# A change to a kernel

A Trainium2 kernel in raw Bass. Each change is traced through the code before it is run; then its result is given, and at the end why.

## The inputs

From the reference program:

~~~python
kernel_name = 'mk_prb_d2_jaxref_r8_5e99e5'
~~~

The reference program's inputs, by name, type and shape:

~~~text
L0_attn_x: float32 [8, 1024, 128]
L0_attn_g1: float32 [128]
L0_attn_b1: float32 [128]
L0_attn_Wqkv_a: float32 [128, 384]
L0_attn_bqkv_a: float32 [384]
L0_attn_Wp_a: float32 [128, 128]
L0_attn_bp_a: float32 [128]
L0_attn_Wqkv_s: float32 [128, 384]
L0_attn_bqkv_s: float32 [384]
L0_attn_Wo_s: float32 [128, 128]
L0_attn_bo_s: float32 [128]
L0_attn_Wo: float32 [128, 128]
L0_attn_bo: float32 [128]
L0_attn_gm: float32 [128]
L0_attn_bm: float32 [128]
L0_attn_W1: float32 [128, 512]
L0_attn_b1m: float32 [512]
L0_attn_W2: float32 [512, 128]
L0_attn_b2m: float32 [128]
L0_ffn_router_w: float32 [128, 8]
L0_ffn_router_b: float32 [8]
L0_ffn_w1: float32 [8, 128, 256]
L0_ffn_b1: float32 [8, 256]
L0_ffn_w2: float32 [8, 256, 128]
L0_ffn_b2: float32 [8, 128]
L1_attn_Wg_w: float32 [128, 128]
L1_attn_Wg_b: float32 [128]
L1_attn_Wr_w: float32 [128, 128]
L1_attn_Wr_b: float32 [128]
L1_attn_Wk_w: float32 [128, 128]
L1_attn_Wk_b: float32 [128]
L1_attn_Wv_w: float32 [128, 128]
L1_attn_Wv_b: float32 [128]
L1_attn_Wo_w: float32 [128, 128]
L1_attn_Wo_b: float32 [128]
L1_attn_mg: float32 [128]
L1_attn_mr: float32 [128]
L1_attn_mk: float32 [128]
L1_attn_mv: float32 [128]
L1_attn_w: float32 [16, 8]
L1_attn_u: float32 [16, 8]
L1_ffn_router_w: float32 [8, 128]
L1_ffn_w1: float32 [8, 128, 512]
L1_ffn_w2: float32 [8, 512, 128]
~~~

## The kernel

This version passes the check below. Parts that the changes do not touch are left out, as marked.

~~~python
from contextlib import ExitStack
import concourse.bass as bass
from concourse import mybir
ALU = mybir.AluOpType
ACT = mybir.ActivationFunctionType
F32 = mybir.dt.float32
BF16 = mybir.dt.bfloat16
U32 = mybir.dt.uint32
I32 = mybir.dt.int32
AX_X = mybir.AxisListType.X
P = 128
GT = 4
GC = GT * P
# ... lines 14 to 18 left out
def build(nc, I, out):
# ... lines 20 to 44 left out
    with ExitStack() as ctx:
        def sb(name, shape, dt=F32):
            return ctx.enter_context(nc.sbuf_tensor(name, shape, dt))
        def sem(name):
            return ctx.enter_context(nc.semaphore(name))
# ... lines 50 to 63 left out
        identb = sb("identb", [P, P], BF16)
# ... lines 65 to 135 left out
        wraw = [carve(3 * D) for _ in range(2)]
        braw = [carve(3 * D) for _ in range(2)]
# ... lines 138 to 147 left out
        XN = [carve(GT, P) for _ in range(4)]
        XH = carve(GT, P)
        X1 = [carve(GT, P) for _ in range(2)]
# ... lines 151 to 156 left out
        QF = [carve(GC) for _ in range(3)]
# ... lines 158 to 160 left out
        KST = [carve(GT, P) for _ in range(3)]
        PB = [carve(2, 2, P) for _ in range(4)]
        AB = [carve(4, P) for _ in range(2)]
# ... lines 164 to 187 left out
        GB = [carve(2, GT, P) for _ in range(2)]
        GL = [big[3][:, i * 2 * GC:(i + 1) * 2 * GC].rearrange("p (k j f) -> p k j f", k=2, j=GT) for i in range(4)]
        XB = DF.rearrange("p q (a t) -> p (q a) t", t=P)
        XTm = [carve(P) for _ in range(2)]
        HM = [carve(GC) for _ in range(2)]
        WBU = [carve(GC) for _ in range(2)]
        WBD = [carve(GC) for _ in range(2)]
        YB = [carve(2, P) for _ in range(2)]
# ... lines 196 to 207 left out
        ytab = [carve(2 * TILES).bitcast(U32).rearrange("p (k t) -> p k t", k=2) for _ in range(2)]
        used[0] = L + 4 + 2 * GC
        fx = [carve(GC) for _ in range(2)]
        HS = [carve(4, GC) for _ in range(2)]
# ... lines 212 to 216 left out
        psY = ctx.enter_context(nc.psum_tensor("psY", [P, GC], F32))
# ... lines 218 to 540 left out
        def tables(dve, layer, bank):
# ... lines 542 to 574 left out
            for e in range(1, EX):
                step(V.scalar_tensor_tensor(out=ytmp, in0=dt[layer][:, :, :], scalar=float(e * REG),
                                            in1=gap[:, e - 1:e].unsqueeze(2).to_broadcast([P, 2, TILES]), op0=ALU.is_ge, op1=ALU.mult))
# ... lines 578 to 846 left out
        def mixer_dve(dve):
# ... lines 848 to 867 left out
            def router_start(b):
                dve.wait_ge(S.logit_turn, 2 * b + 2 + START)
                route_start(dve, S.rt1, S.logits1, b + 1 + START, b, psY[:, 0:2 * GT * EX].rearrange("p (a b) -> p a b", b=EX), 1)
# ... lines 871 to 878 left out
            def project(n, q):
# ... lines 880 to 884 left out
                V.tensor_tensor_scan(ACC[:, q, :], l1w[:, 3:4].to_broadcast([P, GC]), KV, 0.0 if q == 0 else ACC[:, 0, GC - 1:GC],
# ... lines 886 to 906 left out
            def batch(b, follows, more):
# ... lines 908 to 928 left out
                destinations(dve, 1, b, psY[:, 160:160 + 2 * GT * EX], S.dread)
# ... lines 930 to 935 left out
            tables(dve, 1, psY)
            add(2 * B - 2)
            add(2 * B - 1)
        def mixer_pe(pe):
# ... lines 940 to 947 left out
            def router(n, q, b):
# ... lines 949 to 951 left out
                for j in range(GT):
                    c = 1 + q * GC + j * P
                    m = T.matmul(psY[:, (q * GT + j) * EX:(q * GT + j + 1) * EX], xT[:, c:c + P], rw1[:, :], start=True, stop=True)
# ... lines 955 to 984 left out
            def batch(b, follows, more):
# ... lines 986 to 998 left out
                rank_of(pe, 1, b, psY[:, 160:160 + 2 * GT * EX]).then_inc(S.rank[1], 1)
# ... lines 1000 to 1005 left out
            totals(pe, 1, psY)
# ... lines 1007 to 1033 left out
        def dve_rest(dve):
            dve.wait_ge(S.tabi, 3 + START)
            tables(dve, 0, psY)
# ... lines 1037 to 1041 left out
        def pe_rest(pe):
            totals(pe, 0, psY)
# ... lines 1044 to 1055 left out
        def _(sp):
# ... lines 1057 to 1160 left out
        def _(pool):
            V = nc.gpsimd
            done = 0
            zero = [(ident[:, :], 0.0), (identb[:, :], 0.0), (keep[:, :, :], BIG), (mown[:, :], 0.0), (tri[:, :], 1.0),
# ... lines 1165 to 1192 left out
            picks = [(ident[:, :], ALU.not_equal, 1.0, 0, [[-1, P]], 1), (identb[:, :], ALU.not_equal, 1.0, 0, [[-1, P]], 1),
# ... lines 1194 to 1226 left out
            def prefill(n):
# ... lines 1228 to 1230 left out
                V.tensor_tensor(X1[n % 2], XN[n % 4], bcb[:, :].unsqueeze(1).to_broadcast([P, GT, D]), ALU.add).then_inc(S.x0, 1)
# ... lines 1232 to 1355 left out
        def _(act):
# ... lines 1357 to 1364 left out
            V.activation(rw1[:, :], psY[:, 0:EX], ACT.Copy).then_inc(S.actset, 1)
            V.activation(bfm[:, :], psY[:, 16:20], ACT.Copy).then_inc(S.actset, 1)
# ... lines 1367 to 1478 left out
        def route_start(eng, steps, read, read_at, n, logits, layer):
# ... lines 1480 to 1483 left out
            V.tensor_tensor(lg_, logits, rb[:, layer, :].unsqueeze(1).to_broadcast([P, tiles, EX]), ALU.add).then_inc(read, 1)
# ... lines 1485 to 1487 left out
            V.tensor_tensor(lg_, lg_, mx_.unsqueeze(2).to_broadcast([P, tiles, EX]), ALU.subtract).then_inc(steps, 1)
        def route_sum(eng, steps, exps, n, layer):
# ... lines 1490 to 1498 left out
            V.tensor_tensor(lg_, lg_, mx_.unsqueeze(2).to_broadcast([P, tiles, EX]), ALU.mult).then_inc(steps, 1)
# ... lines 1500 to 1509 left out
        def route_pick(eng, steps, n, layer):
# ... lines 1511 to 1517 left out
            for k in range(2):
                V.tensor_tensor(both[:, k], iot[:, :].unsqueeze(1).to_broadcast([P, tiles, EX]),
                                idf[:, 0:tiles, k].unsqueeze(2).to_broadcast([P, tiles, EX]), ALU.is_equal).then_inc(steps, 1)
            eng.wait_ge(steps, base + 8 + 2 * tiles)
            V.tensor_tensor(osum[:, 0:tiles, :], both[:, 0], both[:, 1], ALU.add).then_inc(steps, 1)
        def route_weights(eng, steps, n, layer):
# ... lines 1524 to 1533 left out
            V.tensor_tensor(wk[layer][:, n * tiles:(n + 1) * tiles, :], t8[:, 0:tiles, 0:2],
                            mx_.unsqueeze(2).to_broadcast([P, tiles, 2]), ALU.mult).then_inc(steps, 1)
# ... lines 1536 to 1541 left out
        def _(dve):
# ... lines 1543 to 1556 left out
            V.tensor_tensor(bc_row[0:1, :], psY[0:1, 32:32 + D], bo_row[0:1, :], ALU.add).then_inc(S.dveset, 1)
# ... lines 1558 to 1582 left out
            def causal(t, i):
                src = bank("a", t, i)
                dve.wait_ge(S.ol, 4 * t + i - 1 + START)
                V.tensor_tensor(AB[i % 2], src.rearrange("p (b c) -> p b c", c=P), tri[:, :].unsqueeze(1).to_broadcast([P, 4, P]), ALU.mult)\
                    .then_inc(S.dfree, 1)
            def select(t, q):
                w = PB[q % 4]
                dve.wait_ge(S.afree, aturn["s", t, q] + 1 + START)
                if first(t):
                    w = w.rearrange("p a b c -> p (a b c)")[:, 0:2 * P].rearrange("p (a c) -> p a c", a=2)
                    V.tensor_tensor(w, w, keep[:, 1, :].unsqueeze(1).to_broadcast([P, 2, P]), ALU.min).then_inc(S.seld, 1)
                else:
                    w = w.rearrange("p a b c -> p a (b c)")
                    V.tensor_tensor(w, w, keep[:, :, :].rearrange("p b c -> p (b c)").unsqueeze(1).to_broadcast([P, 2, 2 * P]), ALU.min)\
# ... lines 1597 to 1639 left out
            def state(t):
                dve.wait_ge(S.state, state_of(t) + START)
                dve.wait_ge(S.ol, 4 * (t - 1) + START)
                V.tensor_tensor(SB[t % 2][:, :, 0:E + 1], psY[:, 0:H * (E + 1)].rearrange("p (h e) -> p h e", h=H),
                                bd[:, :].unsqueeze(2).to_broadcast([P, H, E + 1]), ALU.mult).then_inc(S.sb, 1)
            def attended_softmax(u):
# ... lines 1646 to 1649 left out
                V.tensor_tensor(h_e(ATM[:, 0, :]), heads[:, :, 0:E], rec[:, 0, :].unsqueeze(2).to_broadcast([P, H, E]),
                                ALU.mult).then_inc(S.at, 1)
            def attended_linear(u):
# ... lines 1653 to 1657 left out
                V.tensor_tensor(h_e(ATM[:, 1, :]), heads[:, :, 0:E], rec[:, 1, :].unsqueeze(2).to_broadcast([P, H, E]),
# ... lines 1659 to 1706 left out
                            attended_softmax(t - 1)
                        if g > 0 and at == (1, 5):
                            hidden_aggregate(g - 1)
                        if attends(g) and q == 7 and not first(t + 1):
                            state(t + 1)
                        if preps(g):
                            if at == (0, 0):
                                norm_stats(n, 0)
                                norm_stats(n, 1)
                            if at == (0, 1):
                                norm_stats(n, 2)
                                norm_stats(n, 3)
                            if at == (0, 2):
                                norm_aggregate(n)
                            if at == (0, 5):
                                norm_apply(n, 0)
                                norm_apply(n, 1)
                            if at == (0, 6):
                                norm_apply(n, 2)
                                norm_apply(n, 3)
                            if at == (1, 2):
                                router(n)
                            if at == (1, 3):
                                residue(n, 0)
                            if at == (1, 4):
                                residue(n, 1)
                            if at == (1, 5):
                                linear(n, 0)
                            if at == (1, 6):
                                linear(n, 1)
                            if at >= (1, 7) and at <= (2, 2):
                                values(n, 8 * j + q - 15)
                            if at == (2, 0):
                                route_sum(dve, S.rt0, S.rt0_exp, n, 0)
                            if at == (2, 3):
                                route_top(dve, S.rt0, n, 0)
                            if at == (2, 4):
                                route_pick(dve, S.rt0, n, 0)
                            if at == (2, 5):
                                linear_sum(n)
                            if at == (2, 7):
                                route_weights(dve, S.rt0, n, 0)
                            if at == (3, 0):
                                dispatch(n)
                        if maxes(g) and at == (3, 3):
                            max_rows(g + 1)
            dve_rest(dve)
        @block.tensor
        def _(pe):
            T = nc.tensor
            pe.wait_ge(S.loaded, n_load[0])
            pe.wait_ge(S.consts, N_CONSTS)
            for i in range(8):
                m = T.transpose(ring[i // 4][:, 0, :].rearrange("p (a b) -> p a b", a=GT)[:, i % 4, :], wsq[:, i, :], ident[:, :])
            m.then_inc(S.wT, 1)
            T.transpose(psY[:, 0:EX], rw1r[:, :], ident[0:EX, 0:EX])
            pe.wait_ge(S.bperm, 4)
            for i in range(4):
                T.matmul(psY[:, 16 + i:17 + i], btmp[0:1, i, :], ones_row[0:1, 0:1], start=True, stop=True)
            pe.wait_ge(S.wTc, 3)
            pe.wait_ge(S.bsum, 1)
            T.matmul(psY[0:1, 32:32 + D], bcol[:, 2:3], wsq[:, 2, :], start=True, stop=True)
            T.matmul(psT[:, 0, :], wsqA[:, 0, :], wsq[:, 2, :], start=True, stop=True)
            T.matmul(psT[:, 1, :], wsqA[:, 1, :], wsq[:, 2, :], start=True, stop=True).then_inc(S.wmixed, 1)
            pe.wait_ge(S.actset, 5)
            pe.wait_ge(S.dveset, 19)
            T.matmul(psT[:, 3, :], ones_row[:, :], bc_row[0:1, :], start=True, stop=True).then_inc(S.bcast, 1)
            T.transpose(psY[:, 0:EX], rw1r[:, :], ident[0:EX, 0:EX]).then_inc(S.setup, 1)
            pe.wait_ge(S.setup, SETUP)
            def tile(j):
                return slice(j * P, (j + 1) * P)
            def dbank(*key):
                pe.wait_ge(S.dfree, dturn[key] - 1 + START)
                return ring[0][:, dturn[key] % 2, :]
            def abank(*key):
                pe.wait_ge(S.afree, aturn[key] - 1 + START)
                return ring[1][:, aturn[key] % 2, :]
            def scores(t, q):
                g, j = divmod(t, GT)
                qs, ks = QS[g % 3], KS[g % 3]
                if j == 0 and q == 0:
                    pe.wait_ge(S.mrow, 48 * (g + 1) + START)
                bank = abank("s", t, q)
                for b in range(2):
                    hd = 2 * q + b
                    query = qs[0:QKM, hd, tile(j)]
                    own = ks[0:QKM, hd, tile(j)]
                    if first(t):
                        m = T.matmul(bank[:, tile(b)], own, query, start=True, stop=True)
                    else:
                        before = ks[0:QKM, hd, tile(j - 1)] if j > 0 else KS[(g - 1) % 3][0:QKM, hd, tile(GT - 1)]
                        T.matmul(bank[:, tile(2 * b)], before, query, start=True, stop=True)
                        m = T.matmul(bank[:, tile(2 * b + 1)], own, query, start=True, stop=True)
                m.then_inc(S.aturn, 1)
            def maxima(t, k):
                g, j = divmod(t, GT)
                qs, ks = QS[g % 3], KS[g % 3]
                if j == 0 and k == 0:
                    pe.wait_ge(S.stack[0][g % 2], 144 * (g // 2 + 1) + START)
                bank = dbank("m", t, k)
                hs = max_heads(t, k)
                if first(t):
                    T.matmul(bank.rearrange("p (h c) -> p h c", c=P), identb[:, :], mown[:, :].unsqueeze(1).to_broadcast([P, 4, P]),
                             start=True, stop=True)
                    for i, hd in enumerate(hs):
                        m = T.matmul(bank[:, tile(i)], qs[0:QK, hd, tile(j)], ks[0:QK, hd, tile(j)], start=False, stop=True,
                                     skip_group_check=True)
                else:
                    w = P + 32
                    edges = bank[:, 0:w * len(hs)].rearrange("p (h a b) -> p h a b", a=5, b=32)[:, :, 0:5:4, :]
                    T.matmul(edges, identb[:, :], medge[:, :, :].unsqueeze(1).to_broadcast([P, len(hs), 2, 32]), start=True, stop=True,
                             skip_group_check=True)
                    for i, hd in enumerate(hs):
                        for r in range(4):
                            c = 32 * r
                            query = qs[0:QK, hd, j * P + c:j * P + c + 32]
                            o = bank[c:c + 32, i * w:(i + 1) * w]
                            if j > 0:
                                m = T.matmul(o, query, ks[0:QK, hd, (j - 1) * P + c:(j - 1) * P + c + w], start=False, stop=True,
                                             skip_group_check=True)
                            else:
                                T.matmul(o[:, 0:P - c], query, KS[(g - 1) % 3][0:QK, hd, GC - P + c:GC], start=False, stop=True,
                                         skip_group_check=True)
                                m = T.matmul(o[:, P - c:w], query, ks[0:QK, hd, 0:c + 32], start=False, stop=True,
                                             skip_group_check=True)
                m.then_inc(S.dturn, 1)
            def products(t, i):
                g, j = divmod(t, GT)
                if j == 0 and i == 0:
                    pe.wait_ge(S.stack[1][g % 2], 144 * (g // 2 + 1) + START)
                bank = dbank("a", t, i)
                for k in range(4):
                    hd = 4 * i + k
                    m = T.matmul(bank[:, tile(k)], KS[g % 3][LR:LR + QK, hd, tile(j)], QS[g % 3][LR:LR + QK, hd, tile(j)],
                                 start=True, stop=True)
                m.then_inc(S.dturn, 1)
            def attended(t, p):
                g, j = divmod(t, GT)
                pe.wait_ge(S.selp, 4 * t + p + 1 + START)
                pe.wait_ge(S.seld, 4 * t + p + 1 + START)
                pe.wait_ge(S.oas, t + START)
                for a in range(4):
                    hd = 4 * p + a
                    w = PB[(2 * p + a // 2) % 4].rearrange("p a b c -> p (a b c)")
                    before = VA[g % 3][:, j - 1, hd, :] if j > 0 else VA[(g - 1) % 3][:, GT - 1, hd, :]
                    own = VA[g % 3][:, j, hd, :]
                    blocks = [own] if first(t) else [before, own]
                    for n, v in enumerate(blocks):
                        c = len(blocks) * (a % 2) + n
                        m = T.matmul(psA[32 * a:32 * a + E + 1, p, :], v, w[:, tile(c)], start=(n == 0), stop=(n == len(blocks) - 1),
                                     skip_group_check=True)
                m.then_inc(S.pv, 1)
            def linear(t, i):
                g, j = divmod(t, GT)
                pe.wait_ge(S.dfree, dturn["a", t, i] + 1 + START)
                pe.wait_ge(S.ols, t + START)
                if i == 0 and not first(t):
                    pe.wait_ge(S.sb, state_of(t) + START)
                    for k in range(4):
                        T.matmul(psL[:, k, :], SB[t % 2][:, 4 * k:4 * k + 4, :].rearrange("p h e -> p (h e)"), QF[g % 3][:, tile(j)],
                                 start=(k == 0), stop=True, skip_group_check=True)
                for a in range(4):
                    m = T.matmul(psL[32 * a:32 * a + E + 1, i, :], VL[g % 3][:, j, 4 * i + a, :], AB[i % 2][:, a, :],
                                 start=first(t), stop=True, skip_group_check=True)
                m.then_inc(S.ol, 1)
            def state(t):
                g, j = divmod(t, GT)
                pe.wait_ge(S.kst, g + 1 + START)
                pe.wait_ge(S.sb, state_of(t) + START)
                T.matmul(psY[:, 0:H * (E + 1)], KST[g % 3][:, j, :], VL[g % 3][:, j, :, :].rearrange("p h e -> p (h e)"),
                         start=first(t), stop=True, skip_group_check=True).then_inc(S.state, 1)
            def turn_softmax(u):
                pe.wait_ge(S.oas, u + 1 + START)
                pe.wait_ge(S.x1, u + START)
                pe.wait_ge(S.hT, (u + 1) // GT - 1 + ((u + 1) % GT > 1) + START)
                for a in range(4):
                    m = T.transpose(psT[:, a, :], OAs[:, a, :], ident[:, :])
                m.then_inc(S.t1, 1)
            def turn_linear(u):
                pe.wait_ge(S.ols, u + 1 + START)
                pe.wait_ge(S.at, u + 1 + START)
                for a in range(4):
                    m = T.transpose(psT[:, a, :], OLs[:, a, :], ident[:, :])
                m.then_inc(S.t2, 1)
            def turn_mixed(u):
                pe.wait_ge(S.lt, u + 1 + START)
                for a in range(2):
                    m = T.transpose(psT[:, a, :], ATM[:, a, :], ident[:, :])
                m.then_inc(S.y, 1)
            def mixed(u):
                pe.wait_ge(S.ast, u + 1 + START)
                T.matmul(psT[:, 2, :], AST[:, 0, :], wmix[:, 0, :], start=True, stop=False)
                T.matmul(psT[:, 2, :], AST[:, 1, :], wmix[:, 1, :], start=False, stop=True).then_inc(S.mix, 1)
            def hidden_turn(n):
                pe.wait_ge(S.hn, 4 * n + 4 + START)
                pe.wait_ge(S.x1, min(GT * (n + 1) + 1, TILES) + START)
                for j in range(GT):
                    m = T.transpose(psT[:, j, :], X1[n % 2][:, j, :], ident[:, :])
                m.then_inc(S.hT_turn, 1)
            def features(n, k):
                bank = abank("p", n, k)
                pe.wait_ge(S.lnp, 12 * n + 12 + START)
                if k == 1:
                    pe.wait_ge(S.xh, 4 * n + 4 + START)
                for j in range(GT):
                    m = T.transpose(bank[:, tile(j)], (XN[n % 4], XH)[k][:, j, :], ident[:, :])
                m.then_inc(S.aturn, 1)
            def logits(n):
                bank = dbank("p", n, 0)
                pe.wait_ge(S.afree, aturn["p", n, 0] + 1 + START)
                for j in range(GT):
                    m = T.matmul(bank[:, j * EX:(j + 1) * EX], xnT[:, tile(j)], rw0[:, :], start=True, stop=True)
                m.then_inc(S.dturn, 1)
            def queries_keys(n, i):
                bank = dbank("p", n, 1 + i)
                pe.wait_ge(S.afree, aturn["p", n, 1] + 1 + START)
                T.matmul(bank, wfm[:, i, :], xhT, start=True, stop=True).then_inc(S.dturn, 1)
            def token_major(n, j):
                bank = dbank("p", n, 5 + j)
                T.matmul(bank[:, 0:3 * D], xhT[:, tile(j)], wtm[:, :, :].rearrange("p a b -> p (a b)"), start=True, stop=True)\
                    .then_inc(S.dturn, 1)
            def ranks(n):
                bank = dbank("r", n)
                rank_of(pe, 0, n, bank[:, 0:GT * EX]).then_inc(S.dturn, 1)
            def minus_rows(n):
                bank = abank("m", n)
                pe.wait_ge(S.mparts, 4 * n + 4 + START)
                for j in range(GT):
                    m = T.transpose(bank.bitcast(BF16)[0:3 * H, tile(j)], MS[:, j, :], identb[:, :])
                m.then_inc(S.aturn, 1)
            for g in PERIODS:
                n = g + 2
                for j in range(GT):
                    t = GT * g + j
                    for q in range(8):
                        at = j, q
                        if attends(g):
                            scores(t, q)
                        if max_turn(g, j, q):
                            maxima(*max_turn(g, j, q))
                        if attends(g) and q % 2 == 0:
                            products(t, q // 2)
                        if attends(g) and q in (4, 6):
                            attended(t, q // 2 - 2)
                        if attends(g) and q in (3, 5, 7):
                            linear(t, q // 2 - 1)
                        if 0 <= t - 1 < TILES:
                            if q == 0:
                                attended(t - 1, 2)
                            if q == 1:
                                linear(t - 1, 3)
                            if q == 2:
                                attended(t - 1, 3)
                        if g > 0 and at == (2, 4):
                            hidden_turn(g - 1)
                        if 0 <= t - 1 < TILES:
                            if q == 5:
                                turn_softmax(t - 1)
                            if q == 7:
                                turn_linear(t - 1)
                        if 0 <= t - 2 < TILES:
                            if q == 1:
                                turn_mixed(t - 2)
                            if q == 2:
                                mixed(t - 2)
                        if attends(g) and q == 6 and not first(t + 1):
                            state(t)
                        if preps(g):
                            if at == (0, 7):
                                features(n, 0)
                            if at == (1, 1):
                                features(n, 1)
                            if at == (1, 2):
                                logits(n)
                            if at >= (1, 3) and at <= (1, 6):
                                queries_keys(n, q - 3)
                            if at >= (1, 7) and at <= (2, 2):
                                token_major(n, 8 * j + q - 15)
                            if at == (3, 0):
                                ranks(n)
                        if maxes(g) and at == (3, 5):
                            minus_rows(g + 1)
            pe_rest(pe)
_OUTS = [((8, 1024, 128), 'float32')]
def kernel(**inputs):
    import numpy as _np
    import concourse.bacc as _bacc
    from concourse import mybir as _mybir
    from concourse.bass_utils import run_bass_kernel_spmd as _run
    nc = _bacc.Bacc("TRN2", target_bir_lowering=False, num_devices=1)
    arrays, I = {}, {}
    for name in inputs:
        a = _np.ascontiguousarray(inputs[name])
        arrays[f"in_{name}_dram"] = a
        I[name] = nc.dram_tensor(f"in_{name}_dram", a.shape, _mybir.dt.from_np(a.dtype), kind="ExternalInput").ap()
    shape, dtype = _OUTS[0]
    out = nc.dram_tensor("out_0_dram", shape, _mybir.dt.from_np(_np.dtype(dtype)), kind="ExternalOutput").ap()
    build(nc, I, out)
    r = _run(nc, [arrays], core_ids=[0])
    return r.results[0]["out_0_dram"]
~~~

## The check

Each version is built for the chip and then run in the instruction-level simulator with its race detector on. The run must end, and the outputs must be finite and agree with the reference within bounds. A version can fail by a data race, a semaphore race, a deadlock, NaN or inf, wrong values, a read of memory that it has not written, or a refusal by the build. The simulator fills memory that was never written with NaN and refuses most reads of bytes that still belong to an earlier tile. The race detector takes semaphore waits and drains, with what follows from them, as order. Queue order serves between TensorE's matmuls and transposes, except in the row-tile case below; on another engine it does not order a compute instruction's write after an earlier compute instruction's read, whatever the distance. It also counts as data races, when nothing orders them, two engines on one PSUM bank and 32-partition quadrant, reads included; two matmuls from different row tiles of one tiling mode into one bank and quadrant; and two Pool instructions in which different Q7 cores both read or both write the same 16 partitions, the cores being counted from each operand's start partition. A wait on an engine's compute instruction covers its earlier compute instructions. Most reads of SBUF or PSUM bytes last written under another tensor's name are refused, padding included.

## Change 1, to the kernel above

~~~diff
--- before.py
+++ after.py
@@ -1798,6 +1798,10 @@
                         T.matmul(bank[:, tile(2 * b)], before, query, start=True, stop=True)
                         m = T.matmul(bank[:, tile(2 * b + 1)], own, query, start=True, stop=True)
                 m.then_inc(S.aturn, 1)
+            def keep_clock():
+                for _ in range(2):
+                    T.matmul(psY[:, GC - 2 * P:GC], identb[:, :], identb[:, :].unsqueeze(1).to_broadcast([P, 2, P]), start=False, stop=True,
+                             skip_group_check=True)
             def maxima(t, k):
                 g, j = divmod(t, GT)
                 qs, ks = QS[g % 3], KS[g % 3]
@@ -1942,6 +1946,7 @@
                         at = j, q
                         if attends(g):
                             scores(t, q)
+                            keep_clock()
                         if max_turn(g, j, q):
                             maxima(*max_turn(g, j, q))
                         if attends(g) and q % 2 == 0:
~~~

### Trace

1. Hunk one adds `keep_clock()` in the TensorE block: two matmuls into `psY[:, GC - 2 * P:GC]`, which is columns 256 to 511 on 128 partitions. The stationary operand is `identb`, the moving operand is `identb` broadcast to [128, 2, 128], with `start=False`. It has no wait and no increment. Hunk two calls it after `scores(t, q)` whenever `attends(g)` holds, so eight times per tile. No tag, semaphore or SBUF write is added.

2. Are the operands legal? `identb` is `sb("identb", [P, P], BF16)`, written by Pool during setup. `pe.wait_ge(S.setup, SETUP)` precedes the main loop, and `maxima` uses the same tensor in the same roles. The output is 256 fp32 columns, which fits one matmul. `GC = 4 * 128 = 512`, so psY is 512 * 4 = 2048 bytes per partition, exactly one bank. The new columns and every other psY use therefore lie in one bank.

3. Does `start=False` add onto unwritten data? The setup matmuls into psY at columns 0, 16 and 32 use `start=True`, or are transposes. The Trainium skill's PSUM page says a first-flag matmul clears the written bits of the whole bank over the quadrants it writes. The last setup write, `T.transpose(psY[:, 0:EX], ...)`, covers 128 partitions. If it clears the bits, the first keep_clock matmul overwrites with finite identity values, and later ones add 0 or 1. No printed read between these calls touches columns 256 to 511.

4. Does it disturb the running state in columns 0 onward? `state(t)` on TensorE accumulates in `psY[:, 0:H * (E + 1)]` with `start=first(t)`. Heads are indexed `4 * p + a` with p and a up to 3, so H = 16. The head outputs fill D = 128 columns, so E = 8 and the width is 144. These columns are disjoint from 256 to 511. `start=False` clears no bits, and a written bit is per quadrant and column, so the sums survive. A first-tile `start=True` clears the keep_clock bits, which merely makes the next one overwrite. The values hold.

5. Who else touches the bank while the loop runs? DVE's `state(t)` reads `psY[:, 0:H * (E + 1)]` into SB after `dve.wait_ge(S.state, state_of(t) + START)`. That read is on all four quadrants of the bank keep_clock writes. Disjoint columns do not help, since the collision is by bank and quadrant.

6. Trace of the first trip, t = 0 with tile 1 not first. At q = 6 TensorE runs scores, keep_clock, maxima, products, attended, linear-free slots, then `state(0)`, whose completion increments `S.state`. DVE, at its q = 7, calls `state(1)`, passes the wait, and reads psY. TensorE goes on to q = 7: `scores(0, 7)`, then keep_clock writes psY.

7. Is the q = 7 keep_clock held until that read ends? Between `state(0)` and it, the printed TensorE waits are those of `scores`: `pe.wait_ge(S.afree, aturn[key] - 1 + START)`, about an earlier use of ring[1]. That is a turn of the score bank, not the DVE read that increments `S.sb`. The wait on the read is `pe.wait_ge(S.sb, state_of(t) + START)`, found in `linear(t, 0)` for the next tile at its q = 3 and in the next `state(t)`. Both stand after the q = 7 keep_clock.

8. Could the afree wait cover the read indirectly? The incrementers of `afree` are left out. But DVE's read waits for `S.ol` at `4 * (t - 1) + START` with t = 1, and comes in DVE's program at q = 7, while score bank turns concern scores two turns back, at q = 5. Nothing printed makes such a turn depend on the read at q = 7. At tile 1, q = 0, 1 and 2 add three more keep_clock calls before `linear(1, 0)` reaches its `S.sb` wait.

9. Middle and last trips: the same pair recurs at each tile with `not first(t + 1)`. Only the calls up to q = 6 are ordered before the read: keep_clock at q = 6 precedes `state(t)` on TensorE, whose `S.state` increment DVE awaits. At the tail, `totals(pe, 0, psY)` follows on the same engine. No wait was added, so no deadlock arises.

10. The finding: DVE's read of psY and the keep_clock writes of tile 1 at q = 0, 1 and 2 share a bank and quadrants with no order. Numbers and operands are otherwise sound, so the race detector is expected to stop the run on a PSUM conflict.

Verdict before the run: it fails with a data race (chance of passing: 5 in 100).

### Result

The version failed with a data race.

~~~text
PsumBankConflict: PSUM bank conflict (core 0): DVE READ(psY) and the earlier PE WRITE(psY) both use PSUM bank 7, partitions 0-31, and nothing orders them: the earlier instruction is PE instruction #535 and engine DVE is only synchronized with PE instructions through #521.
Prior Instruction I-17423 :  PE Matmult out=[dt.float32@psY_set+256:[[512, 128], [1, 256]]] in=[dt.bfloat16@identb_set:[[128, 128], [0, 2], [1, 128]], dt.bfloat16@identb_set:[[128, 128], [1, 128]]] start_tensor_calc=False stop_tensor_calc=True tile_size=(128, 128) tile_position=(0, 0) 
Current Instruction I-9917 : DVE TensorTensor wait:S[ol]>=64 out=[dt.float32@SB1_set:[[512, 128], [32, 16], [1, 9]]] in=[dt.float32@psY_set:[[512, 128], [1, 144]], dt.float32@bd_set:[[16, 128], [1, 16], [0, 9]]] op=AluOpType.mult  update:S[sb]++1
~~~

## Trying a fix

Steps 5 and 8 found this. DVE's I-9917 reads psY columns 0 to 143 into SB1. PE's I-17423, #535, is keep_clock's write at psY+256, beyond the #521 that DVE is synchronized with. The write needs a bank TensorE already owns; the one scores has just taken suffices.

~~~diff
--- before.py
+++ after.py
@@ -1788,4 +1788,5 @@
                     pe.wait_ge(S.mrow, 48 * (g + 1) + START)
                 bank = abank("s", t, q)
+                keep_clock(bank)
                 for b in range(2):
                     hd = 2 * q + b
@@ -1799,7 +1800,7 @@
                         m = T.matmul(bank[:, tile(2 * b + 1)], own, query, start=True, stop=True)
                 m.then_inc(S.aturn, 1)
-            def keep_clock():
+            def keep_clock(bank):
                 for _ in range(2):
-                    T.matmul(psY[:, GC - 2 * P:GC], identb[:, :], identb[:, :].unsqueeze(1).to_broadcast([P, 2, P]), start=False, stop=True,
+                    T.matmul(bank[:, 0:2 * P], identb[:, :], identb[:, :].unsqueeze(1).to_broadcast([P, 2, P]), start=True, stop=True,
                              skip_group_check=True)
             def maxima(t, k):
@@ -1947,5 +1948,4 @@
                         if attends(g):
                             scores(t, q)
-                            keep_clock()
                         if max_turn(g, j, q):
                             maxima(*max_turn(g, j, q))
~~~

The extra matmuls follow the afree wait and precede the aturn increment, so the score bank is TensorE's. Both branches of scores then overwrite columns 0 to 255 with start=True, and psY is left alone. Counts and space are unchanged. The remaining risk is a row-tile or group complaint between the full-height matmul and the QKM-row ones; maxima already mixes such operands in one bank, so it weighs little. Chance of passing: 93 in 100.

The patched version passed the check.

The run confirms the cure: no psY write by `keep_clock` is left, and the score-bank fillers raise no row-tile or group complaint. The patched version was not run on a chip. Both fillers per `scores` call stay, and no wait is added. Before the patch the fillers already followed that call's `S.afree` wait, because they came after `scores`. Now they come ahead of the score matmuls, so the scores and the `S.aturn` increment stand behind them. The increments of `S.afree` are in left-out lines; that they follow the other engine's use of the score bank is borne out by the pass, not by printed code.

## Why change 1 failed

The check and the Trainium skill's PSUM page both order accesses by bank and quadrant, so disjoint columns do not help. Before the change, the `S.sb` wait in `state(t)` kept TensorE's next loop write to psY behind DVE's read. The `keep_clock` writes came earlier in the queue than that wait and had none of their own. By that page an overlap on a chip raises `PSUM_COLLISION` and corrupts the read, so the result on a chip can be wrong; not run there.

The trace in hindsight. The forecast before the run of change 1 was right. Steps 5 to 8 decided it.

Step 2 is false in "`maxima` uses the same tensor in the same roles": in `maxima` `identb` is only the stationary operand, and the moving operand of those matmuls is `mown` or `medge`.

Step 8 undercounts in "q = 0, 1 and 2 add three more keep_clock calls before `linear(1, 0)`": at q = 3 `keep_clock()` also runs before `linear`, so there are four calls, eight matmuls.

Step 4's width of 144 is confirmed by the message. Step 8's dismissal of `afree` rested on left-out increments; the message settles it for the reported pair. Counted through the kernel, #535 belongs to the `keep_clock` call of tile 1 at q = 0, and the q = 7 call of step 6 lies before #521, so the message does not confirm that call: DVE's read is ordered after it. Step 9's "recurs at each tile" was not traced for tile j = 1, where `queries_keys` may add waits after `state(t)`.

The pass of the patched version bears out step 2 on `identb` as both operands with 256 output columns. It does not settle the claims of steps 3 and 4 about values in psY, because the patched fillers no longer write there.

To carry over. When filler matmuls are added into unused columns of a PSUM tensor, list every other engine's access to that bank and quadrant and find the wait that orders each one, because separate columns give no protection.
